# A change to a kernel

A Trainium2 kernel in raw Bass. Each change is traced through the code before it is run; then its result is given, and at the end why.

## The inputs

From the reference program:

~~~python
kernel_name = 'mk_gnn_preln_d2_gnn_r32_9a7814'
~~~

The reference program's inputs, by name, type and shape:

~~~text
x: float32 [50000, 128]
src: int32 [25000]
dst: int32 [25000]
edge_attr_128: float32 [25000, 128]
L0_gnn_W: float32 [128, 128]
L0_gnn_b: float32 [128]
L0_gnn_eps: float32 [1]
L1_gnn_u: float32 [16, 128]
L1_gnn_W1: float32 [128, 512]
L1_gnn_b1: float32 [128]
L1_gnn_W2: float32 [128, 384]
L1_gnn_b2: float32 [128]
~~~

## The kernel

This version passes the check below. Parts that the changes do not touch are left out, as marked.

~~~python
from contextlib import ExitStack
import concourse.bass as bass
from concourse import mybir
ALU = mybir.AluOpType
ACT = mybir.ActivationFunctionType
AX = mybir.AxisListType
F32 = mybir.dt.float32
I32 = mybir.dt.int32
P = 128
D = 128
N = 50000
E = 25000
SUPER = 1024
CHUNKS = SUPER // P
NB = -(-N // SUPER)
ROWS = NB * SUPER
TILES = 5
WINDOW = TILES * P
E_TILES = -(-E // P)
E_PAD = 101 * 256
N_TILES = ROWS // P
LN_EPS = 1e-5
STATS = 22
FAR = 65535.0
SEARCH_ROW = 256
SEARCH_ROWS = 98
MARKS = [0, 176, 336, 400]
LEAST = [0, 128, 140, 180]
MOST = [128, 320, 256, 320]
HALF = SUPER // 2
HALVES = 2 * NB
HALF_CHUNKS = HALF // P
T_GROUPS = HALF_CHUNKS
HALF_WINDOW = 320
MAIN, REST = 256, 64
BLOCK = 32
NODE_RANGE = [(h * HALF + lo, h * HALF + hi) for h in range(2) for lo, hi in ((0, MARKS[2]), (MARKS[1], HALF))]
LATE = HALF - MARKS[3]
OH_AT = [sum(hi - lo for lo, hi in NODE_RANGE[:c]) for c in range(TILES)]
OH_COLS = OH_AT[4] + 2 * LATE
OHT_COLS = 2 * REST
AHEAD, PAIR_SLOTS, X_SLOTS = 6, 8, 4
DST_FROM, LOAD_FROM = 9, 24
assert MOST[0] <= P <= LEAST[1] and MOST[2] <= MAIN and MOST[3] <= HALF_WINDOW <= LEAST[2] + LEAST[3]
assert HALVES == SEARCH_ROWS
assert LATE <= P and PAIR_SLOTS >= AHEAD + 2
C_W1, C_W2, C_W0, C_ID = 0, 512, 896, 1024
C_U, C_B0, C_B1, C_B2, C_EPS, C_PIDX = 1152, 1153, 1154, 1155, 1156, 1157
C_COLS = 1158
L_THR, L_LEAST, L_MOST, L_LAST = 0, 4, 8, 12
L_COLS = 13
def gnn_kernel(nc, x, pairs, dst, dst_last, eaT, consts, limits, iota, src_col, dst_col, dstf_col, out):
    h1_dram = nc.dram_tensor("h1_scratch", (ROWS, D), F32, kind="Internal").ap()
    x1t_dram = nc.dram_tensor("x1t_scratch", (D, ROWS), F32, kind="Internal").ap()
    x1_dram = nc.dram_tensor("x1_scratch", (ROWS, D), F32, kind="Internal").ap()
    agg_dram = nc.dram_tensor("agg_scratch", (ROWS, D), F32, kind="Internal").ap()
    x_chunk, h1_chunk = [t[:, :].rearrange("(t j p) d -> t p j d", j=CHUNKS, p=P) for t in (x, h1_dram)]
    dst_rows = dst.rearrange("(q e) -> q e", e=SEARCH_ROW)
    with ExitStack() as ctx:
        def sb(name, shape, dt=F32):
            return ctx.enter_context(nc.sbuf_tensor(name, shape, dt))
        fast_sems = ctx.enter_context(ExitStack())
        general_sems = ctx.enter_context(ExitStack())
        sem_stack = [ctx]
        def sem(name):
            return sem_stack[-1].enter_context(nc.semaphore(name))
        def ring(name, n):
            return [sem(f"{name}{i}") for i in range(n)]
        K = sb("consts_sb", [P, C_COLS])
        iota_n = sb("iota_n", [P, SUPER])
        w0s = sb("w0s", [P, P])
        c_cols = sb("c_cols", [P, 2])
        self_scale = sb("self_scale", [P, STATS])
        eps_ln = sb("eps_ln", [P, 1])
        c1_col, c2_col = c_cols[:, 0:1], c_cols[:, 1:2]
        starts = sb("starts", [1, HALVES], I32)
        PW = sb("pair_windows", [P, NB, TILES, 4], I32)
        rel = sb("rel", [P, NB, TILES])
        XD = sb("XD", [P, X_SLOTS, CHUNKS, D])
        flag_i = sb("flag_i", [1, 1], I32)
        w1 = [K[:, C_W1 + i * P:C_W1 + (i + 1) * P] for i in range(4)]
        w2 = [K[:, C_W2 + i * P:C_W2 + (i + 1) * P] for i in range(3)]
        w0 = K[:, C_W0:C_W0 + P]
        ident = K[:, C_ID:C_ID + P]
        pidx = K[:, C_PIDX:C_PIDX + 1]
        ps = [ctx.enter_context(nc.psum_tensor(f"ps{i}", [P, 1024], F32)) for i in range(2)]
        pw = ctx.enter_context(nc.psum_tensor("pw", [P, 2048], F32))
        ps += [pw[:, 0:1024], pw[:, 1024:2048]]
        pair_in = ring("pair_in", PAIR_SLOTS)
        x_in = ring("x_in", X_SLOTS)
        def window_start(eng, half):
            return eng.value_load(starts[0:1, half:half + 1], min_val=0, max_val=E)
        def load_pairs(eng, t, h):
            at = window_start(eng, 2 * t + h)
            eng.dma_start(PW[:, t, 2 * h:2 * h + 2, :], pairs[bass.ds(at, MAIN), :].rearrange("(c p) w -> p c w", p=P))\
               .then_inc(pair_in[t % PAIR_SLOTS], 16)
            eng.dma_start(PW[REST * h:REST * (h + 1), t, 4, :], pairs[bass.ds(at + MAIN, REST), :])\
               .then_inc(pair_in[t % PAIR_SLOTS], 16)
        with ExitStack() as setup:
            def ssb(name, shape, dt=F32):
                return setup.enter_context(nc.sbuf_tensor(name, shape, dt))
            A = ssb("dst_a", [SEARCH_ROWS, SEARCH_ROW])
            B = ssb("dst_b", [SEARCH_ROWS, SEARCH_ROW])
            in_order = ssb("in_order", [SEARCH_ROWS, SEARCH_ROW])
            lasts = ssb("lasts", [SEARCH_ROWS, SEARCH_ROWS])
            below = ssb("below", [SEARCH_ROWS, T_GROUPS, SEARCH_ROW])
            part_row = ssb("part_row", [SEARCH_ROWS, T_GROUPS, SEARCH_ROW])
            full = ssb("full", [SEARCH_ROWS, T_GROUPS])
            full_i = ssb("full_i", [SEARCH_ROWS, T_GROUPS], I32)
            partial = ssb("partial", [SEARCH_ROWS, T_GROUPS])
            before = ssb("before", [SEARCH_ROWS, T_GROUPS])
            ok = ssb("ok", [SEARCH_ROWS, 1])
            ones_col = ssb("ones_col", [P, 1])
            L = ssb("limits_sb", [SEARCH_ROWS, L_COLS])
            reach = ssb("reach", [SEARCH_ROWS, HALF_CHUNKS])
            enough = ssb("enough", [SEARCH_ROWS, HALF_CHUNKS])
            few = ssb("few", [SEARCH_ROWS, HALF_CHUNKS])
            good = ssb("good", [SEARCH_ROWS, 1])
            eps1 = ssb("eps1", [P, 4])
            dst_in = sem("dst_in")
            last_in = sem("last_in")
            const_in = sem("const_in")
            limits_in = sem("limits_in")
            iota_in = sem("iota_in")
            memsets = sem("memsets")
            s_link = sem("s_link")
            order_link = sem("order_link")
            part_in = sem("part_in")
            full_ready = sem("full_ready")
            before_ready = sem("before_ready")
            before_turned = sem("before_turned")
            starts_ready = sem("starts_ready")
            reach_ready = sem("reach_ready")
            tested = sem("tested")
            good_ready = sem("good_ready")
            good_counted = sem("good_counted")
            c_made = sem("c_made")
            eps_link = sem("eps_link")
            table_loaded = sem("table_loaded")
            block = setup.enter_context(nc.Block())
            @block.sync
            def _(sp):
                sp.dma_start(lasts[:, :], dst_last.rearrange("(a e) -> a e", a=1).partition_broadcast(SEARCH_ROWS))\
                  .then_inc(last_in, 16)
                sp.dma_start(K[:, :], consts).then_inc(const_in, 16)
                sp.dma_start(iota_n[:, :], iota.rearrange("(a e) -> a e", a=1).partition_broadcast(P))\
                  .then_inc(iota_in, 16)
                sp.wait_ge(part_in, 16 * T_GROUPS)
                sp.dma_start(XD[:, 0, :, :], x_chunk[0]).then_inc(x_in[0], 16)
                sp.wait_ge(iota_in, 16)
                sp.wait_ge(starts_ready, 1)
                load_pairs(sp, 0, 0)
                load_pairs(sp, 1, 0)
            @block.scalar
            def _(act):
                act.dma_start(L[:, :], limits).then_inc(limits_in, 16)
                act.dma_start(A[:, :], dst_rows[0:SEARCH_ROWS, :]).then_inc(dst_in, 16)
                act.dma_start(B[:, :], dst[1:SEARCH_ROWS * SEARCH_ROW + 1].rearrange("(q e) -> q e", e=SEARCH_ROW))\
                   .then_inc(dst_in, 16)
                act.wait_ge(memsets, 1)
                nc.scalar.activation(c_cols[:, 0:1], eps_ln[:, :], ACT.Sqrt).then_inc(table_loaded, 1)
                act.wait_ge(starts_ready, 1)
                load_pairs(act, 0, 1)
                load_pairs(act, 1, 1)
            @block.gpsimd
            def _(pool):
                pool.wait_ge(full_ready, 1)
                for g in range(T_GROUPS):
                    nc.gpsimd.indirect_dma_start(
                        out=part_row[:, g, :], out_offset=None, in_=dst_rows,
                        in_offset=bass.IndirectOffsetOnAxis(ap=full_i[:, g:g + 1], axis=0)).then_inc(part_in, 16)
                pool.wait_ge(part_in, 16 * T_GROUPS)
            @block.tensor
            def _(pe):
                pe.wait_ge(const_in, 16)
                nc.tensor.matmul(ps[2][:, 0:1], w1[3], K[:, C_U:C_U + 1], start=True, stop=True)
                nc.tensor.matmul(ps[2][:, 1:2], w2[2], K[:, C_U:C_U + 1], start=True, stop=True).then_inc(c_made, 1)
                pe.wait_ge(before_ready, 1)
                nc.tensor.matmul(ps[0][0:1, 0:HALVES], before[:, 0:1], ident[0:SEARCH_ROWS, 0:SEARCH_ROWS], start=True,
                                 stop=True)
                nc.tensor.matmul(ps[1][0:HALVES, 0:1], ident[0:SEARCH_ROWS, 1:SEARCH_ROWS + 1], before[:, 0:1],
                                 start=True, stop=True).then_inc(before_turned, 1)
                pe.wait_ge(good_ready, 1)
                nc.tensor.matmul(ps[3][0:1, 0:1], good[:, :], ones_col[0:SEARCH_ROWS, :], start=True, stop=True)\
                  .then_inc(good_counted, 1)
            @block.vector
            def _(dve):
                nc.vector.memset(eps_ln[:, :], LN_EPS).then_inc(memsets, 1)
                nc.vector.memset(ones_col[:, :], 1.0).then_inc(memsets, 1)
                dve.wait_ge(last_in, 16)
                dve.wait_ge(limits_in, 16)
                thr = L[:, L_THR:L_THR + T_GROUPS]
                nc.vector.tensor_tensor(
                    below[:, :, 0:SEARCH_ROWS],
                    lasts[:, :].unsqueeze(1).broadcast_to([SEARCH_ROWS, T_GROUPS, SEARCH_ROWS]),
                    thr.unsqueeze(2).broadcast_to([SEARCH_ROWS, T_GROUPS, SEARCH_ROWS]), ALU.is_lt).then_inc(s_link, 1)
                dve.wait_ge(s_link, 1)
                nc.vector.tensor_reduce(full[:, :], below[:, :, 0:SEARCH_ROWS], AX.X, ALU.add).then_inc(s_link, 1)
                dve.wait_ge(s_link, 2)
                nc.vector.tensor_copy(full_i[:, :], full[:, :]).then_inc(full_ready, 1)
                dve.wait_ge(dst_in, 32)
                nc.vector.tensor_tensor(in_order[:, :], B[:, :], A[:, :], ALU.is_ge).then_inc(order_link, 1)
# ... lines 203 to 246 left out
        with ExitStack() as scope:
            def fsb(name, shape, dt=F32):
                return scope.enter_context(nc.sbuf_tensor(name, shape, dt))
            G_SLOTS, S_SLOTS = 3, 3
            XG = fsb("XG", [P, G_SLOTS, TILES, D])
            H = fsb("H", [P, 2, CHUNKS, D])
            HE = fsb("HE", [P, 2, TILES, D])
            OH = fsb("OH", [P, 2, OH_COLS])
            RT = fsb("RT", [P, SUPER])
            X1T = fsb("X1T", [P, S_SLOTS, SUPER])
            H1 = fsb("H1", [P, S_SLOTS, CHUNKS, D])
            ST = fsb("ST", [P, 2, STATS, 3])
            SD = fsb("SD", [P, 2, STATS])
            RS = fsb("RS", [P, 2, STATS])
            RX = fsb("RX", [P, 2, STATS])
            NMR = fsb("NMR", [P, 2, STATS])
            Y_SLOTS, E_SLOTS, D_SLOTS = 3, 3, 16
            YD = fsb("YD", [P, Y_SLOTS, CHUNKS, D])
            YG = fsb("YG", [P, E_SLOTS, TILES, D])
            EA = fsb("EA", [P, E_SLOTS, 2, HALF_WINDOW])
            DB = fsb("DB", [P, E_SLOTS, 2, REST])
            YS = fsb("YS", [P, D_SLOTS, 4, D])
            XR = fsb("XR", [P, 2, SUPER])
            OHT = fsb("OHT", [P, 2, OHT_COLS])
            H1T = fsb("H1T", [P, 2, SUPER])
            SELT = fsb("SELT", [P, WINDOW])
            ZR = H[:, :, :, :].rearrange("p q j d -> p q (j d)")
            MSGT, M2 = [HE[:, q, :, :].rearrange("p c d -> p (c d)") for q in range(2)]
            SRCT = RT[:, 0:WINDOW]
# ... lines 276 to 299 left out
            ys_in = ring("ys_in", D_SLOTS)
            ea_in = ring("ea_in", E_SLOTS)
            db_in = ring("db_in", E_SLOTS)
            xr_in = ring("xr_in", 2)
            oht_ready = sem("oht_ready")
            oh2_ready = sem("oh2_ready")
            src_made = sem("src_made")
            sel_made = sem("sel_made")
            src_kept = sem("src_kept")
            h1t_made = sem("h1t_made")
            sel_kept = sem("sel_kept")
            msg_made = sem("msg_made")
            rest_made = sem("rest_made")
# ... lines 313 to 321 left out
            def stat_range(i):
                return 0 if i + 2 < NB else 14, STATS if i >= 1 else 14
            def stored_of(t):
                return 16 * (t // S_SLOTS + 1)
            def columns(t):
                return slice(t * SUPER, (t + 1) * SUPER)
            def fast_sync(sp):
                def load_x(t):
                    if t >= X_SLOTS:
                        sp.wait_ge(z_made, t - X_SLOTS + 1)
                    sp.dma_start(XD[:, t % X_SLOTS, :, :], x_chunk[t]).then_inc(x_in[t % X_SLOTS], 16)
                def load_window(t):
                    if t >= E_SLOTS:
                        sp.wait_ge(sel_made, t - E_SLOTS + 1)
                        sp.wait_ge(msg_made, t - E_SLOTS + 1)
                    for h in range(2):
                        at = window_start(sp, 2 * t + h)
                        sp.dma_start(DB[:, t % E_SLOTS, h, :],
                                     dst[bass.ds(at + MAIN, REST)].rearrange("(a e) -> a e", a=1).partition_broadcast(P))\
                          .then_inc(db_in[t % E_SLOTS], 16)
                        sp.dma_start(EA[:, t % E_SLOTS, h, :], eaT[:, bass.ds(at, HALF_WINDOW)])\
                          .then_inc(ea_in[t % E_SLOTS], 16)
                def load_h1(t):
                    if t >= Y_SLOTS:
                        sp.wait_ge(sel_made, t - Y_SLOTS + 1)
                        sp.wait_ge(h1t_made, t - Y_SLOTS + 1)
                    sp.wait_ge(h1_stored[t % S_SLOTS], stored_of(t))
                    sp.dma_start(YD[:, t % Y_SLOTS, :, :], h1_chunk[t]).then_inc(yd_in[t % Y_SLOTS], 16)
                def load_x1t(t):
                    if t >= 2:
                        sp.wait_ge(out_ready, t - 1)
                    sp.wait_ge(x1t_stored[t % S_SLOTS], stored_of(t))
                    sp.dma_start(XR[:, t % 2, :], x1t_dram[:, columns(t)]).then_inc(xr_in[t % 2], 16)
# ... lines 355 to 395 left out
            INSIDE = 4 * (D_SLOTS - 8)
            def fast_pool(pool):
                def fetch_dst(t, c):
                    nc.gpsimd.indirect_dma_start(
                        out=YS[:, t % D_SLOTS, c, :], out_offset=None, in_=h1_dram[0:min(t + 2, NB) * SUPER, :],
                        in_offset=bass.IndirectOffsetOnAxis(ap=PW[:, t, c, 1:2], axis=0))\
                        .then_inc(ys_in[t % D_SLOTS], 16)
                def fetch_src(t):
                    for c in range(TILES):
                        nc.gpsimd.indirect_dma_start(
                            out=YG[:, t % E_SLOTS, c, :], out_offset=None, in_=h1_dram,
                            in_offset=bass.IndirectOffsetOnAxis(ap=PW[:, t, c, 0:1], axis=0))\
                            .then_inc(yg_in[t % E_SLOTS], 16)
# ... lines 409 to 443 left out
            def fast_vector(dve):
                def pair_stats(t, k, rows):
                    return nc.vector.bn_stats(ST[:, t % 2, 2 * k:2 * k + 2, :].rearrange("p a b -> p (a b)"), rows)
                def stats_own(t):
                    dve.wait_ge(x_in[t % X_SLOTS], 16 * (t // X_SLOTS + 1))
                    for k in range(4):
                        pair_stats(t, k, XD[:, t % X_SLOTS, 2 * k:2 * k + 2, :].rearrange("p j d -> p d j"))
                def stats_fetched(t):
                    dve.wait_ge(g_in[t % G_SLOTS], 16 * TILES * (t // G_SLOTS + 1))
                    for k, c in enumerate((0, 2, 3)):
                        last = pair_stats(t, 4 + k, XG[:, t % G_SLOTS, c:c + 2, :].rearrange("p j d -> p d j"))
                    last.then_inc(stat_x, 1)
                def stats_x1(t):
                    dve.wait_ge(x1_made, t + 1)
                    for k in range(4):
                        last = pair_stats(t + 1, 7 + k, ps[2 + t % 2][:, 2 * k * D:(2 * k + 2) * D]
                                          .rearrange("p (j d) -> p d j", d=D))
                    last.then_inc(stat_x1, 1)
                def coefs(i):
                    q = i % 2
                    lo, hi = stat_range(i)
                    dve.wait_ge(sd_made, i + 3)
                    nc.vector.reciprocal(RS[:, q, lo:hi], SD[:, q, lo:hi]).then_inc(rs_made, 1)
                    dve.wait_ge(rs_made, i + 3)
                    nc.vector.tensor_tensor(RX[:, q, lo:hi], RS[:, q, lo:hi], self_scale[:, lo:hi], ALU.mult)\
                      .then_inc(rx_made, 1)
                    dve.wait_ge(rx_made, i + 3)
                    nc.vector.scalar_tensor_tensor(out=NMR[:, q, lo:hi], in0=ST[:, q, lo:hi, 1], scalar=-1.0,
                                                   in1=RX[:, q, lo:hi], op0=ALU.mult, op1=ALU.mult).then_inc(nmr_made, 1)
                def fetched_h(t):
                    q = t % 2
                    dve.wait_ge(stat_x, t + 1)
                    if t >= 2:
                        dve.wait_ge(r_made, t - 1)
                    for c in range(TILES):
                        s = 8 + c if c < 4 else 13
                        last = nc.vector.tensor_scalar(HE[:, q, c, :], XG[:, t % G_SLOTS, c, :], ST[:, q, s, 1:2], 0.0,
                                                       ALU.subtract, ALU.max)
                    last.then_inc(he_made, 1)
                def onehots(t):
                    q = t % 2
                    dve.wait_ge(rel_ready, t + 1)
                    dve.wait_ge(rx_made, t + 1)
                    for c in range(TILES):
                        s = 8 + c if c < 4 else 13
                        last = nc.vector.tensor_scalar(onehot_of(q, c), nodes_of(c), rel[:, t, c:c + 1],
                                                       RX[:, q, s:s + 1], ALU.is_equal, ALU.mult)
                    last.then_inc(onehot, 1)
                def onehot_of(q, c):
                    if c < 4:
                        return OH[:, q, OH_AT[c]:OH_AT[c + 1]]
                    return OH[:, q, OH_AT[4]:OH_COLS].rearrange("p (h n) -> p h n", h=2)
                def nodes_of(c):
                    if c < 4:
                        return iota_n[:, NODE_RANGE[c][0]:NODE_RANGE[c][1]]
                    return iota_n[:, :].rearrange("p (h n) -> p h n", h=2)[:, :, MARKS[3]:]
                for i in range(-2, NB + 1):
                    if 0 <= i + 1 < NB:
# ... lines 502 to 515 left out
                def onehot_t(t):
                    dve.wait_ge(db_in[t % E_SLOTS], 32 * (t // E_SLOTS + 1))
                    if t >= 2:
                        dve.wait_ge(sel_made, t - 1)
                    for h in range(2):
                        last = nc.vector.tensor_scalar(OHT[:, t % 2, h * REST:(h + 1) * REST], DB[:, t % E_SLOTS, h, :],
                                                       pidx, float(t * SUPER + (h + 1) * HALF - P), ALU.subtract,
                                                       ALU.is_equal)
                    last.then_inc(oht_ready, 1)
                def onehot_2(t):
                    if t == 0:
                        dve.wait_ge(r_made, NB)
                    if t >= 2:
                        dve.wait_ge(z2_made, t - 1)
                    for c in range(TILES):
                        last = nc.vector.tensor_scalar(onehot_of(t % 2, c), nodes_of(c), rel[:, t, c:c + 1], None,
                                                       ALU.is_equal)
                    last.then_inc(oh2_ready, 1)
                def turn_h1(t):
                    dve.wait_ge(yd_in[t % Y_SLOTS], 16 * (t // Y_SLOTS + 1))
                    if t >= 2:
                        dve.wait_ge(w2a_made, t - 1)
                    h1 = YD[:, t % Y_SLOTS, :, :]
                    h1t = H1T[:, t % 2, :].rearrange("p (j n) -> p j n", j=CHUNKS)
                    for f in range(0, P, BLOCK):
                        for n in range(0, P, BLOCK):
                            last = nc.vector.transpose(h1t[f:f + BLOCK, :, n:n + BLOCK], h1[n:n + BLOCK, :, f:f + BLOCK])
                    last.then_inc(h1t_made, 1)
                def finish(t):
                    dve.wait_ge(z2_kept, t + 1)
                    dve.wait_ge(xr_in[t % 2], 16 * (t // 2 + 1))
                    nc.vector.tensor_tensor(XR[:, t % 2, :], ZR[:, t % 2, :], XR[:, t % 2, :], ALU.add)\
                        .then_inc(out_ready, 1)
                for i in range(-2, NB + 2):
                    if 0 <= i < NB:
                        turn_h1(i)
                        onehot_2(i)
                    if i + 2 < NB:
                        onehot_t(i + 2)
                    if 0 <= i - 2:
                        finish(i - 2)
            def fast_scalar(act):
                def normalise(t, half):
                    q = t % 2
                    if half == 0:
                        act.wait_ge(nmr_made, t + 1)
                        if t >= 2:
                            act.wait_ge(r_made, t - 1)
                    for j in range(4 * half, 4 * half + 4):
                        last = nc.scalar.activation(H[:, q, j, :], XD[:, t % X_SLOTS, j, :], ACT.Relu,
                                                    bias=NMR[:, q, j:j + 1], scale=RX[:, q, j:j + 1])
                    last.then_inc(h_ready, 1)
                for i in range(-2, NB + 2):
                    t = i - 2
                    if 0 <= t < NB:
                        q = (t + 1) % 2
                        act.wait_ge(nmr_made, t + 4)
                        if t >= S_SLOTS:
                            act.wait_ge(h1_stored[t % S_SLOTS], 16 * (t // S_SLOTS))
                        for j in range(CHUNKS):
                            last = nc.scalar.activation(H1[:, t % S_SLOTS, j, :], ps[2 + t % 2][:, j * D:(j + 1) * D],
                                                        ACT.Relu, bias=NMR[:, q, 14 + j:15 + j],
                                                        scale=RX[:, q, 14 + j:15 + j])
                        last.then_inc(h1_ready, 1)
                    if 0 <= i + 1 < NB:
                        normalise(i + 1, 0)
                    if 0 <= i < NB:
                        act.wait_ge(r_made, i + 1)
                        if i >= 1:
                            act.wait_ge(z_made, i)
                        nc.scalar.copy(RT[:, 0:HALF], ps[0][:, 0:HALF]).then_inc(rt_left, 1)
                    if 0 <= i + 1 < NB:
                        normalise(i + 1, 1)
                    if i <= NB:
                        lo, hi = stat_range(i)
                        if i + 2 < NB:
                            act.wait_ge(stat_x, i + 3)
                        if i >= 1:
                            act.wait_ge(stat_x1, i)
                        nc.scalar.activation(SD[:, i % 2, lo:hi], ST[:, i % 2, lo:hi, 2], ACT.Sqrt, bias=eps_ln[:, :],
                                             scale=1.0 / D).then_inc(sd_made, 1)
                    if 0 <= i < NB:
                        if i >= S_SLOTS:
                            act.wait_ge(x1t_stored[i % S_SLOTS], 16 * (i // S_SLOTS))
                        for half in range(2):
                            act.wait_ge(z_made if half else z_left, i + 1)
                            at = slice(half * HALF, (half + 1) * HALF)
                            nc.scalar.activation(X1T[:, i % S_SLOTS, at], ps[1][:, at], ACT.Identity,
                                                 bias=K[:, C_B0:C_B0 + 1]).then_inc(x1t_ready, 1)
                bank4, bank6, bank7 = 0, 1024, 1536
                for i in range(-1, NB + 1):
                    t = i - 1
                    if t >= 0:
                        act.wait_ge(z2_made, t + 1)
                        if t >= 2:
                            act.wait_ge(out_ready, t - 1)
                        nc.scalar.activation(ZR[:, t % 2, :], ps[1][:, :], ACT.Relu, bias=c2_col).then_inc(z2_kept, 1)
                    if 0 <= i < NB:
                        act.wait_ge(rest_made, i + 1)
                        nc.scalar.activation(MSGT[:, 512:640], pw[:, bank6:bank6 + P], ACT.Relu,
                                             bias=c1_col).then_inc(rest_kept, 1)
                        act.wait_ge(msg_made, i + 1)
                        nc.scalar.activation(MSGT[:, 0:512], pw[:, bank7:bank7 + 512], ACT.Relu,
                                             bias=c1_col).then_inc(msg_kept, 1)
                    t = i + 1
                    if t < NB:
                        act.wait_ge(sel_made, t + 1)
                        nc.scalar.copy(SELT[:, :], pw[:, bank4:bank4 + 640]).then_inc(sel_kept, 1)
                    if 0 <= i < NB:
                        act.wait_ge(m2_made, i + 1)
                        nc.scalar.copy(M2[:, 0:512], pw[:, bank7:bank7 + 512])
                        nc.scalar.copy(M2[:, 512:640], ps[0][:, 0:P]).then_inc(m2_kept, 1)
                    if t < NB:
                        act.wait_ge(src_made, t + 1)
                        nc.scalar.copy(SRCT[:, :], pw[:, bank6 - 128:bank6 + 512]).then_inc(src_kept, 1)
            def fast_tensor(pe):
                for i in range(NB + 1):
                    q, to = i % 2, ps[0]
                    if i < NB:
                        for j in range(CHUNKS):
                            if j % 4 == 0:
                                pe.wait_ge(h_ready, 2 * i + j // 4 + 1)
                                if i >= 1:
                                    pe.wait_ge(rt_right if j else rt_left, i)
                            nc.tensor.matmul(to[:, j * P:(j + 1) * P], H[:, q, j, :], ident, is_transpose=True,
                                             start=(j % 4 == 0), stop=False, skip_group_check=True)
                    t = i - 1
                    if t >= 0:
                        if t >= 2:
                            pe.wait_ge(h1_ready, t - 1)
                        for j in range(CHUNKS):
                            if j % 4 == 0:
                                pe.wait_ge(x1t_ready, 2 * t + 1 + j // 4)
                            last = nc.tensor.matmul(ps[2 + t % 2][:, j * P:(j + 1) * P],
                                                    X1T[:, t % S_SLOTS, j * P:(j + 1) * P], ident, is_transpose=True,
                                                    start=True, stop=True, skip_group_check=True)
                        last.then_inc(x1_made, 1)
                    if i < NB:
                        pe.wait_ge(he_made, i + 1)
                        pe.wait_ge(onehot, i + 1)
                        for c, (lo, hi) in enumerate(NODE_RANGE):
                            nc.tensor.matmul(to[:, lo:hi], HE[:, q, c, :], OH[:, q, OH_AT[c]:OH_AT[c + 1]], start=False,
                                             stop=False, skip_group_check=True)
                        for h in range(2):
                            at = OH_AT[4] + h * LATE
                            last = nc.tensor.matmul(to[:, (h + 1) * HALF - LATE:(h + 1) * HALF], HE[:, q, 4, :],
                                                    OH[:, q, at:at + LATE], start=False, stop=True, skip_group_check=True)
                        last.then_inc(r_made, 1)
                        for j in range(CHUNKS):
                            nc.tensor.matmul(ps[1][:, j * P:(j + 1) * P], XD[:, i % X_SLOTS, j, :], ident,
                                             is_transpose=True, start=(j % 4 == 0), stop=False, skip_group_check=True)
                        for half in range(2):
                            pe.wait_ge(rt_right if half else rt_left, i + 1)
                            at = slice(half * HALF, (half + 1) * HALF)
                            nc.tensor.matmul(ps[1][:, at], w0s[:, :], RT[:, at], start=False, stop=True,
                                             skip_group_check=True).then_inc(z_made if half else z_left, 1)
                pe.wait_ge(rt_left, NB)
                pe.wait_ge(rt_right, NB)
                pe.wait_ge(x1t_ready, 2 * NB)
                pe.wait_ge(h1_ready, NB)
                spare, z = ps[0], ps[1]
                sel, tail, srcs, msg = pw[:, 0:512], pw[:, 512:1024], pw[:, 1024:1536], pw[:, 1536:2048]
                def select(t, j):
                    h1, last = YD[:, t % Y_SLOTS, j, :], None
                    if j % 2 == 1:
                        c = j // 2
                        if c == 0:
                            pe.wait_ge(ys_in[t % D_SLOTS], 64 * (t // D_SLOTS + 1))
                        last = nc.tensor.matmul(sel[:, c * P:(c + 1) * P], YS[:, t % D_SLOTS, c, :], ident,
                                                is_transpose=True, start=True, stop=True, skip_group_check=True)
                    if j % HALF_CHUNKS == HALF_CHUNKS - 1:
                        h = j // HALF_CHUNKS
                        last = nc.tensor.matmul(tail[:, h * REST:(h + 1) * REST], h1,
                                                OHT[:, t % 2, h * REST:(h + 1) * REST], start=True, stop=True,
                                                skip_group_check=True)
                    return last
                def from_h1(t):
                    pe.wait_ge(h1t_made, t + 1)
                    if t >= 1:
                        pe.wait_ge(z2_kept, t)
                    for half in range(2):
                        at = slice(half * 512, half * 512 + 512)
                        last = nc.tensor.matmul(z[:, at], w2[0], H1T[:, t % 2, at], start=True, stop=False,
                                                skip_group_check=True)
                    last.then_inc(w2a_made, 1)
                def message(k, to, w, v):
                    return nc.tensor.matmul(to, w, v, start=(k == 0), stop=(k == 2), skip_group_check=True)
                for i in range(-1, NB + 1):
                    t = i - 1
                    if t >= 0:
                        if t >= 1:
                            from_h1(t)
                        pe.wait_ge(m2_kept, t + 1)
                        pe.wait_ge(oh2_ready, t + 1)
                        for c, (lo, hi) in enumerate(NODE_RANGE):
                            nc.tensor.matmul(z[:, lo:hi], M2[:, c * P:(c + 1) * P],
                                             OH[:, t % 2, OH_AT[c]:OH_AT[c + 1]], start=False, stop=False,
                                             skip_group_check=True)
                        for h in range(2):
                            at = OH_AT[4] + h * LATE
                            last = nc.tensor.matmul(z[:, (h + 1) * HALF - LATE:(h + 1) * HALF], M2[:, 4 * P:5 * P],
                                                    OH[:, t % 2, at:at + LATE], start=False, stop=True,
                                                    skip_group_check=True)
                        last.then_inc(z2_made, 1)
                    t = i
                    if 0 <= t < NB:
                        pe.wait_ge(src_kept, t + 1)
                        pe.wait_ge(sel_kept, t + 1)
                        pe.wait_ge(ea_in[t % E_SLOTS], 32 * (t // E_SLOTS + 1))
                        ea = EA[:, t % E_SLOTS, :, :]
                        message(0, srcs[:, 0:P], w1[2], ea[:, :, MAIN:])
                        message(1, srcs[:, 0:P], w1[0], SELT[:, 512:640])
                        message(2, srcs[:, 0:P], w1[1], SRCT[:, 0:P]).then_inc(rest_made, 1)
                        if t >= 1:
                            message(0, msg, w1[2], ea[:, :, 0:MAIN])
                            message(1, msg, w1[0], SELT[:, 0:512])
                        message(2, msg, w1[1], SRCT[:, P:]).then_inc(msg_made, 1)
                    t = i + 1
                    if t < NB:
                        pe.wait_ge(yd_in[t % Y_SLOTS], 16 * (t // Y_SLOTS + 1))
                        pe.wait_ge(oht_ready, t + 1)
                        if t >= 2:
                            pe.wait_ge(m2_kept, t - 1)
                        for j in range(CHUNKS):
                            last = select(t, j)
                        last.then_inc(sel_made, 1)
                        if t == 0:
                            from_h1(0)
                            pe.wait_ge(ea_in[0], 32)
                            pe.wait_ge(sel_kept, 1)
                            message(0, msg, w1[2], EA[:, 0, :, 0:MAIN])
                            message(1, msg, w1[0], SELT[:, 0:512])
                        pe.wait_ge(yg_in[t % E_SLOTS], 16 * TILES * (t // E_SLOTS + 1))
                        if t >= 1:
                            pe.wait_ge(rest_kept, t)
                        for c in range(4):
                            nc.tensor.matmul(srcs[:, c * P:(c + 1) * P], YG[:, t % E_SLOTS, c, :], ident,
                                             is_transpose=True, start=True, stop=True, skip_group_check=True)
                    if 0 <= i < NB:
                        pe.wait_ge(msg_kept, i + 1)
                        for c in range(TILES):
                            to = msg[:, c * P:(c + 1) * P] if c < 4 else spare[:, 0:P]
                            last = nc.tensor.matmul(to, MSGT[:, c * P:(c + 1) * P], w2[1], start=True, stop=True,
                                                    skip_group_check=True)
                        last.then_inc(m2_made, 1)
                    if t < NB:
                        pe.wait_ge(sel_kept, t + 1)
                        nc.tensor.matmul(tail[:, 384:512], YG[:, t % E_SLOTS, 4, :], ident, is_transpose=True, start=True,
                                         stop=True, skip_group_check=True).then_inc(src_made, 1)
            table_i = XD[:, 3, :, :].rearrange("p j d -> p (j d)").bitcast(I32)
            g_src, g_dst = table_i[:, 0:E_TILES], table_i[:, E_TILES:2 * E_TILES]
            g_dstf = table_i[:, 2 * E_TILES:3 * E_TILES].bitcast(F32)
            zeros = H[:, 0, :, :]
            g_rows, g_agg, g_same, g_drow = XG[:, 0, 0:2, :], XG[:, 0, 2, :], XG[:, 0, 3, :], XG[:, 0, 4, :]
            g_h, g_hT = XG[:, 1, 0:2, :], XG[:, 1, 2:4, :]
            g_attr, g_new, g_msgT, g_msg = XG[:, 1, 4, :], XG[:, 2, 0, :], XG[:, 2, 1, :], XG[:, 2, 2, :]
            g_idx = XG[:, 2, 3, 0:2].bitcast(I32)
            g_dcol = XG[:, 2, 3, 2:3]
            g_stat = ST[:, 0, 0:2, :]
            g_sd, g_rs = SD[:, 0, 0:2], RS[:, 0, 0:2]
            fast_sems.close()
            sem_stack.append(general_sems)
            tables_in = sem("tables_in")
            zeros_set = sem("zeros_set")
            zeroed = sem("zeroed")
            scattered = ring("scattered", 2)
            stored_rows = ring("stored_rows", 2)
            idx_ready = ring("idx_ready", 2)
            drow_in = ring("drow_in", 2)
            attr_in = sem("attr_in")
            rows_in = ring("rows_in", 2)
            e_done = ring("e_done", 2)
            n_done = ring("n_done", 2)
            agg_in = ring("agg_in", 2)
            same_ready = ring("same_ready", 2)
            e_link = ring("e_link", 2)
            e_var = ring("e_var", 2)
            e_sd = ring("e_sd", 2)
            e_h = ring("e_h", 2)
            e_turned = sem("e_turned")
            e_hT = sem("e_hT")
            e_msg_made = sem("e_msg_made")
            e_msgT = sem("e_msgT")
            e_back = sem("e_back")
            e_msg = sem("e_msg")
            e_sum = ring("e_sum", 2)
            e_new = ring("e_new", 2)
            n_in = ring("n_in", 2)
            n_link = ring("n_link", 2)
            n_var = ring("n_var", 2)
            n_sd = ring("n_sd", 2)
            n_h = ring("n_h", 2)
            n_turned = ring("n_turned", 2)
            n_hT = ring("n_hT", 2)
            n_made = ring("n_made", 2)
            n_zT = ring("n_zT", 2)
            n_back = ring("n_back", 2)
            n_out = ring("n_out", 2)
            pool_passed = sem("pool_passed")
            sp_passed = sem("sp_passed")
            def general_sync(sp):
                for t in range(2):
                    sp.wait_ge(pair_in[t], 64)
                sp.wait_ge(x_in[0], 16)
                sp.dma_start(g_src, src_col).then_inc(tables_in, 16)
                sp.dma_start(g_dst, dst_col).then_inc(tables_in, 16)
                sp.dma_start(g_dstf, dstf_col).then_inc(tables_in, 16)
                sp.wait_ge(tables_in, 48)
                sp.wait_ge(zeros_set, 1)
                for layer, table in enumerate((x, x1_dram)):
                    if layer == 1:
                        sp.wait_ge(stored_rows[0], 16 * N_TILES)
                    for t in range(NB):
                        sp.dma_start(agg_dram[t * SUPER:(t + 1) * SUPER, :].rearrange("(j p) d -> p j d", p=P), zeros)\
                          .then_inc(zeroed, 16)
                    sp.wait_ge(zeroed, 16 * NB * (layer + 1))
                    with sp.Fori(0, E_TILES) as e:
                        sp.wait_ge(e_done[layer], e + 1)
                        sp.sem_inc(sp_passed, 1)
                        sp.dma_start(g_drow, dst[bass.ds(e * P, P)].rearrange("(a e) -> a e", a=1)
                                     .partition_broadcast(P)).then_inc(drow_in[layer], 16)
                        if layer == 1:
                            sp.dma_start(g_attr, eaT[:, bass.ds(e * P, P)]).then_inc(attr_in, 16)
                    sp.wait_ge(e_done[layer], E_TILES + 1)
                    with sp.Fori(0, N_TILES) as n:
                        sp.wait_ge(n_done[layer], n + 1)
                        sp.sem_inc(sp_passed, 1)
                        sp.dma_start(g_rows[:, 0, :], table[bass.ds(n * P, P), :]).then_inc(n_in[layer], 16)
                        sp.dma_start(g_agg, agg_dram[bass.ds(n * P, P), :]).then_inc(n_in[layer], 16)
                        sp.wait_ge(n_out[layer], n + 1)
                        sp.sem_inc(sp_passed, 1)
                        to = out[:, bass.ds(n * P, P)] if layer == 1 else x1_dram[bass.ds(n * P, P), :]
                        sp.dma_start(to, g_new).then_inc(stored_rows[layer], 16)
                        sp.wait_ge(stored_rows[layer], n * 16 + 16)
                        sp.sem_inc(n_done[layer], 1)
                sp.wait_ge(stored_rows[1], 16 * N_TILES)
            def general_pool(pool):
                for layer, table in enumerate((x, x1_dram)):
                    pool.wait_ge(zeroed, 16 * NB * (layer + 1))
                    with pool.Fori(0, E_TILES) as e:
                        pool.wait_ge(idx_ready[layer], e + 1)
                        pool.sem_inc(pool_passed, 1)
                        for k in range(layer + 1):
                            nc.gpsimd.indirect_dma_start(
                                out=g_rows[:, k, :], out_offset=None, in_=table,
                                in_offset=bass.IndirectOffsetOnAxis(ap=g_idx[:, k:k + 1], axis=0))\
                                .then_inc(rows_in[layer], 16)
                        nc.gpsimd.indirect_dma_start(
                            out=g_agg, out_offset=None, in_=agg_dram,
                            in_offset=bass.IndirectOffsetOnAxis(ap=g_idx[:, 1:2], axis=0)).then_inc(agg_in[layer], 16)
                        pool.wait_ge(e_new[layer], e + 1)
                        pool.sem_inc(pool_passed, 1)
                        nc.gpsimd.indirect_dma_start(
                            out=agg_dram, out_offset=bass.IndirectOffsetOnAxis(ap=g_idx[:, 1:2], axis=0),
                            in_=g_new, in_offset=None).then_inc(scattered[layer], 16)
                        pool.wait_ge(scattered[layer], e * 16 + 16)
                        pool.sem_inc(e_done[layer], 1)
                    pool.wait_ge(scattered[layer], 16 * E_TILES)
            def general_vector(dve):
                nc.vector.memset(g_rows[:, 1, :], 0.0)
                nc.vector.memset(zeros, 0.0).then_inc(zeros_set, 1)
                dve.wait_ge(tables_in, 48)
                for layer in range(2):
                    dve.wait_ge(zeroed, 16 * NB * (layer + 1))
                    nc.vector.memset(g_new, 0.0).then_inc(e_done[layer], 1)
                    with dve.Fori(0, E_TILES) as e:
                        dve.wait_ge(e_done[layer], e + 1)
                        nc.vector.tensor_copy(g_dcol, g_dstf[:, bass.ds(e, 1)]).then_inc(e_link[layer], 1)
                        nc.vector.tensor_copy(g_idx[:, 0:1], g_src[:, bass.ds(e, 1)])
                        nc.vector.tensor_copy(g_idx[:, 1:2], g_dst[:, bass.ds(e, 1)]).then_inc(idx_ready[layer], 1)
                        dve.wait_ge(drow_in[layer], e * 16 + 16)
                        dve.wait_ge(e_link[layer], e * 3 + 1)
                        nc.vector.tensor_scalar(g_same, g_drow, g_dcol, None, ALU.is_equal)\
                            .then_inc(same_ready[layer], 1)
                        dve.wait_ge(rows_in[layer], e * (16 * (layer + 1)) + 16 * (layer + 1))
                        nc.vector.bn_stats(g_stat.rearrange("p a b -> p (a b)"),
                                           g_rows.rearrange("p j d -> p d j")).then_inc(e_var[layer], 1)
                        dve.wait_ge(e_sd[layer], e + 1)
                        nc.vector.reciprocal(g_rs[:, 0:layer + 1], g_sd[:, 0:layer + 1]).then_inc(e_link[layer], 1)
                        dve.wait_ge(e_link[layer], e * 3 + 2)
                        for k in range(layer + 1):
                            last = nc.vector.tensor_scalar(g_h[:, k, :], g_rows[:, k, :], g_stat[:, k, 1:2],
                                                           g_rs[:, k:k + 1], ALU.subtract, ALU.mult)
                        last.then_inc(e_link[layer], 1)
                        dve.wait_ge(e_link[layer], e * 3 + 3)
                        for k in range(layer + 1):
                            last = nc.vector.tensor_scalar(g_h[:, k, :], g_h[:, k, :], 0.0, None, ALU.max)
                        last.then_inc(e_h[layer], 1)
                        dve.wait_ge(e_sum[layer], e + 1)
                        dve.wait_ge(agg_in[layer], e * 16 + 16)
                        nc.vector.tensor_tensor(g_new, ps[1][:, 0:P], g_agg, ALU.add).then_inc(e_new[layer], 1)
                    dve.wait_ge(e_done[layer], E_TILES + 1)
                    nc.vector.memset(g_new, 0.0).then_inc(n_done[layer], 1)
                    with dve.Fori(0, N_TILES) as n:
                        dve.wait_ge(n_in[layer], n * 32 + 32)
                        nc.vector.bn_stats(g_stat.rearrange("p a b -> p (a b)"),
                                           g_rows.rearrange("p j d -> p d j")).then_inc(n_var[layer], 1)
                        dve.wait_ge(n_sd[layer], n + 1)
                        nc.vector.reciprocal(g_rs[:, 0:1], g_sd[:, 0:1]).then_inc(n_link[layer], 1)
                        dve.wait_ge(n_link[layer], n * 4 + 1)
                        nc.vector.tensor_scalar(g_h[:, 0, :], g_rows[:, 0, :], g_stat[:, 0, 1:2], g_rs[:, 0:1],
                                                ALU.subtract, ALU.mult).then_inc(n_link[layer], 1)
                        dve.wait_ge(n_link[layer], n * 4 + 2)
                        nc.vector.tensor_scalar(g_h[:, 0, :], g_h[:, 0, :], 0.0, None, ALU.max)\
                            .then_inc(n_link[layer], 1)
                        dve.wait_ge(n_link[layer], n * 4 + 3)
                        if layer == 0:
# ... lines 923 to 963 left out
            def general_tensor(pe):
                for layer in range(2):
                    with pe.Fori(0, E_TILES) as e:
                        pe.wait_ge(same_ready[layer], e + 1)
                        pe.wait_ge(e_h[layer], e + 1)
                        if layer == 1:
# ... lines 970 to 972 left out
                            pe.wait_ge(attr_in, e * 16 + 16)
                            nc.tensor.matmul(ps[2][:, 0:P], w1[1], g_hT[:, 0, :], start=True, stop=False)
                            nc.tensor.matmul(ps[2][:, 0:P], w1[0], g_hT[:, 1, :], start=False, stop=False)
                            nc.tensor.matmul(ps[2][:, 0:P], w1[2], g_attr, start=False, stop=True)\
                              .then_inc(e_msg_made, 1)
                            pe.wait_ge(e_msgT, e + 1)
# ... lines 979 to 998 left out
            def either(eng, fast, slow):
                flag = eng.value_load(flag_i[0:1, 0:1], min_val=0, max_val=1)
                with eng.If(flag != 0):
                    fast(eng)
                with eng.Else():
                    slow(eng)
            @block.sync
            def _(sp):
                either(sp, fast_sync, general_sync)
            @block.gpsimd
            def _(pool):
                either(pool, fast_pool, general_pool)
            @block.tensor
            def _(pe):
                either(pe, fast_tensor, general_tensor)
            @block.scalar
            def _(act):
                either(act, fast_scalar, general_scalar)
            @block.vector
            def _(dve):
                either(dve, fast_vector, general_vector)
def kernel(**inputs):
# ... lines 1021 to 1048 left out
    limits = _np.zeros((SEARCH_ROWS, L_COLS), f4)
    limits[:, L_THR:L_THR + 4] = HALF * _np.arange(HALVES)[:, None] + _np.array(MARKS)[None, :]
    limits[0:HALVES - 1, L_LEAST:L_LEAST + 4] = _np.array(LEAST, f4)
    limits[:, L_MOST:L_MOST + 4] = _np.array(MOST, f4)
# ... lines 1053 to 1057 left out
    def column(v):
        return _np.ascontiguousarray(v.reshape(E_TILES, P).T)
# ... lines 1060 to 1064 left out
    for name, v in laid.items():
        arrays[f"in_{name}_dram"] = v
        args.append(nc.dram_tensor(f"in_{name}_dram", v.shape, _mybir.dt.from_np(v.dtype), kind="ExternalInput").ap())
    out = nc.dram_tensor("out_0_dram", (D, ROWS), _mybir.dt.from_np(_np.dtype('float32')), kind="ExternalOutput").ap()
# ... lines 1069 to 1072 left out
~~~

## The check

Each version is built for the chip and then run in the instruction-level simulator with its race detector on. The run must end, and the outputs must be finite and agree with the reference within bounds. A version can fail by a data race, a semaphore race, a deadlock, NaN or inf, wrong values, a read of memory that it has not written, or a refusal by the build. The simulator fills memory that was never written with NaN and refuses most reads of bytes that still belong to an earlier tile. The race detector takes semaphore waits and drains, with what follows from them, as order. Queue order serves between TensorE's matmuls and transposes, except in the row-tile case below; on another engine it does not order a compute instruction's write after an earlier compute instruction's read, whatever the distance. It also counts as data races, when nothing orders them, two engines on one PSUM bank and 32-partition quadrant, reads included; two matmuls from different row tiles of one tiling mode into one bank and quadrant; and two Pool instructions in which different Q7 cores both read or both write the same 16 partitions, the cores being counted from each operand's start partition. A wait on an engine's compute instruction covers its earlier compute instructions. Most reads of SBUF or PSUM bytes last written under another tensor's name are refused, padding included.

## Change 1, to the kernel above

~~~diff
--- before.py
+++ after.py
@@ -24,7 +24,7 @@
 FAR = 65535.0
 SEARCH_ROW = 256
 SEARCH_ROWS = 98
-MARKS = [0, 176, 336, 400]
+MARKS = [0, 176, 368, 400]
 LEAST = [0, 128, 140, 180]
 MOST = [128, 320, 256, 320]
 HALF = SUPER // 2
@@ -720,7 +720,6 @@
                     t = i
                     if 0 <= t < NB:
                         pe.wait_ge(src_kept, t + 1)
-                        pe.wait_ge(sel_kept, t + 1)
                         pe.wait_ge(ea_in[t % E_SLOTS], 32 * (t // E_SLOTS + 1))
                         ea = EA[:, t % E_SLOTS, :, :]
                         message(0, srcs[:, 0:P], w1[2], ea[:, :, MAIN:])
@@ -740,11 +739,11 @@
                             last = select(t, j)
                         last.then_inc(sel_made, 1)
                         if t == 0:
+                            pe.wait_ge(ea_in[0], 32)
+                            message(0, msg, w1[2], EA[:, 0, :, 0:MAIN])
+                            pe.wait_ge(sel_kept, 1)
+                            message(1, msg, w1[0], SELT[:, 0:512])
                             from_h1(0)
-                            pe.wait_ge(ea_in[0], 32)
-                            pe.wait_ge(sel_kept, 1)
-                            message(0, msg, w1[2], EA[:, 0, :, 0:MAIN])
-                            message(1, msg, w1[0], SELT[:, 0:512])
                         pe.wait_ge(yg_in[t % E_SLOTS], 16 * TILES * (t // E_SLOTS + 1))
                         if t >= 1:
                             pe.wait_ge(rest_kept, t)
~~~

### Trace

1. Hunk 1 changes `MARKS[2]` from 336 to 368. It feeds `NODE_RANGE`, `OH_AT`, `OH_COLS`, the size of `OH`, and the `limits` threshold column. Hunk 2 drops `pe.wait_ge(sel_kept, t + 1)` before the three messages of step t (`SELT`, PSUM banks 6 and 7). Hunk 3, for t == 0, puts message 0 (after `ea_in[0]`) and message 1 (after `sel_kept`) ahead of `from_h1(0)`. This touches bank 7, `ps[1]`, `EA`, `SELT` and `w2a_made`.

2. Shapes. `NODE_RANGE` = (0,368), (176,512), (512,880), (688,1024). Widths are 368, 336, 368, 336, so `OH_AT` = 0, 368, 704, 1072, 1408. `LATE` stays 112, giving `OH_COLS` = 1632 (was 1568). `onehot_of(q, 4)` is 224 columns as 2 x 112, matching `nodes_of(4)`. Each matmul output stays inside one 512-column bank and has the width of its `OH` slice. `OH` grows by 512 bytes per partition. The printed persistent and fast buffers sum to about 173 KiB against about 208 KiB usable, so space is ample.

3. Does widening count an edge wrongly? Chunk 2h holds edges 0..127 of a half and needs their nodes below `MARKS[2]`. Chunk 2h+1 holds edges 128..255 and needs nodes from `MARKS[1]` = 176. Within a half's window each edge of that half sits in one chunk with its own `rel`, so the half's overlapping ranges never double it. A wider first range only admits more valid columns.

4. Do the limits still guard that? The threshold is now 512h + 368. Read against the assert `MOST[0] <= P <= LEAST[1]`, 128 edges must lie below mark 2, and about 184 are expected at 0.5 edge per node. `MOST[1]` = 320 is far above. In the last half, 49664 + 368 = 50032 lies past node 49999, so it counts every real edge, as marks 400 and 512 do. `LEAST` is left zero in that row. The reach code and host padding are partly left out; no printed line ties them to 336. Rest edges use `MARKS[3]`, unchanged.

5. Accumulation: do the new columns 336..367 and 848..879 have a base? Phase one transposes fill all eight 128-column blocks of `ps[0]`, and `from_h1` fills both halves of `z`, with `start=True` first in each bank. The `start=False` matmuls add there as they do in the neighbouring columns.

6. Removed wait: who else orders the write of `SELT` before the read? At step i = -1, t = 0, the t == 0 block waits `sel_kept` 1, and the end of the step waits it again before the `tail` transpose. At i = 0 the messages read `SELT`, with that wait already passed on the same queue. At i = 20 the needed value is 21; step 19 ended with t = 20 and waited for 21. At i = 48 step 47 waited for 49. Also `src_kept` t+1 is incremented by ScalarE after its `SELT` copy, and a wait on it covers the earlier copy.

7. Can `SELT` be overwritten too soon? The copy for t+1 waits `sel_made` t+2, incremented after step t's messages in PE order. The Trainium skill's TensorE page says matmuls complete in program order. Banks 4 and 5 are rewritten by `select(t+1)` only after `sel_kept` t+1 and `src_kept` t+1. This side rests on lines still present.

8. Hunk 3, bank 7: is it free when message 0 starts early? It is the right half of `ps[3]`. PE already waited `h1_ready` >= NB, which follows ScalarE's last reads, and these follow VectorE's statistics through `stat_x1`, `sd_made` and `nmr_made`. ScalarE's concurrent `SELT` copy reads banks 4 and 5 only. `message(0)` starts the group, message 1 adds, and message 2 comes at i = 0; the writes between go to banks 2, 3, 5 and 6, so the bits of bank 7 survive.

9. Are the operands ready? `ea_in[0]` at 32 precedes message 0, and `sel_kept` 1 precedes message 1. `from_h1(0)` keeps its `h1t_made` wait, and `ps[1]` is free by `x1t_ready` 2*NB.

10. Could delaying `w2a_made` make a cycle? Its first waiter is `turn_h1(2)`. `sel_kept` 1 needs only `sel_made` 1, already incremented. `select(0)` passed `oht_ready` 1, so both DB loads of `load_window(0)` were issued; the last EA load follows with no wait between. No path to these leads back through `w2a_made`.

11. Weighing: the riskiest access is the read of `SELT` without its local wait; step i-1's `pe.wait_ge(sel_kept, t + 1)` and `src_kept` close it. Hidden limit code is a small remainder. The forecast is that the kernel passes.

Verdict before the run: it passes the check (chance of passing: 94 in 100).

### Result

The version passed the check. It also gave the right result on a Trainium2 chip.

## Why change 1 passed

A near version failed with a data race:

~~~text
PsumBankConflict: PSUM bank conflict (core 0): Activation READ(pw) and the earlier PE WRITE(pw) both use PSUM bank 6, partitions 0-31, and nothing orders them: the earlier instruction is PE instruction #1590 and engine Activation is only synchronized with PE instructions through #1588.
Prior Instruction I-9572 :  PE Matmult out=[dt.float32@pw_set+1024:[[2048, 128], [1, 128]]] in=[dt.float32@SELT_set+512:[[640, 128], [1, 128]], dt.float32@consts_sb_set:[[1158, 128], [1, 128]]] start_tensor_calc=False stop_tensor_calc=False tile_size=(128, 128) tile_position=(0, 0) 
[cut]
~~~

From that version to this one:

~~~diff
--- before.py
+++ after.py
@@ -720,10 +720,9 @@
                     t = i
                     if 0 <= t < NB:
-                        pe.wait_ge(sel_kept, t + 1)
+                        pe.wait_ge(src_kept, t + 1)
                         pe.wait_ge(ea_in[t % E_SLOTS], 32 * (t // E_SLOTS + 1))
                         ea = EA[:, t % E_SLOTS, :, :]
                         message(0, srcs[:, 0:P], w1[2], ea[:, :, MAIN:])
                         message(1, srcs[:, 0:P], w1[0], SELT[:, 512:640])
-                        pe.wait_ge(src_kept, t + 1)
                         message(2, srcs[:, 0:P], w1[1], SRCT[:, 0:P]).then_inc(rest_made, 1)
                         if t >= 1:
@@ -741,9 +740,9 @@
                         last.then_inc(sel_made, 1)
                         if t == 0:
+                            pe.wait_ge(ea_in[0], 32)
+                            message(0, msg, w1[2], EA[:, 0, :, 0:MAIN])
+                            pe.wait_ge(sel_kept, 1)
+                            message(1, msg, w1[0], SELT[:, 0:512])
                             from_h1(0)
-                            pe.wait_ge(ea_in[0], 32)
-                            pe.wait_ge(sel_kept, 1)
-                            message(0, msg, w1[2], EA[:, 0, :, 0:MAIN])
-                            message(1, msg, w1[0], SELT[:, 0:512])
                         pe.wait_ge(yg_in[t % E_SLOTS], 16 * TILES * (t // E_SLOTS + 1))
                         if t >= 1:
~~~

The easiest place to break is PSUM bank 6. ScalarE's copy `nc.scalar.copy(SRCT[:, :], pw[:, bank6 - 128:bank6 + 512])` reads it, and PE's `message(0, srcs[:, 0:P], ...)` and message 1 then overwrite its first 128 columns. `pe.wait_ge(src_kept, t + 1)` stands before message 0, so the copy has ended.

The near version waited only on `sel_kept` there and on `src_kept` after message 1. Its error names a PE write to `pw_set+1024` from `SELT_set+512`, which is message 1, against an Activation read of bank 6. That read is likely the `SRCT` copy, whose `src_made` wait reaches only #1588, likely the tail transpose. The transposed source columns could also be overwritten before they were copied.

Deleting `pe.wait_ge(sel_kept, t + 1)` is harmless. For the same t ScalarE copies `SELT` before `SRCT`, and by the check's rule a wait on a compute instruction covers its engine's earlier compute instructions; step t-1 also waited for the same `sel_kept` value. The deciding rule, that two engines must not be unordered on one bank and quadrant, comes from the message and the check; the Trainium skill's PSUM page states the hazard for the chip too.

The trace in hindsight. The forecast was right. Step 6 decided it: the `SELT` read stays ordered by the wait in step t-1 and by `src_kept`. 

There is a gap. Steps 6 and 7 use `src_kept` for `SELT` and for banks 4 and 5, but never say that it also holds the messages back from bank 6 while the `SRCT` copy reads it. That is what the near version got wrong.

Recounted: `OH_COLS` 1632, 512 bytes of growth, and a sum of about 173 KiB. Step 4 rested partly on left-out limit code; the pass settles that doubt for the tested inputs, and the order of `from_h1(0)` in the simulator.

To carry over. When one of two neighbouring waits is dropped or moved, list for the remaining one both the data it makes ready and the PSUM bank whose earlier read it ends, and check that it precedes the first write to that bank.
